# Opening hypergraph block: a larger contiguous run of unsplit fp32 chunks, a single incidence scratch until the graph layer drains, and later layer-norm steps

A Trainium2 kernel in raw Bass, reviewed for correctness before it was run.

## The reference

~~~python
import numpy as np
import jax
import jax.numpy as jnp
def _softmax(x, axis=-1):
    return jax.nn.softmax(x, axis=axis)
def _gelu(x):
    return jax.nn.gelu(x, approximate=True)
def _silu(x):
    return jax.nn.silu(x)
def _sigmoid(x):
    return jax.nn.sigmoid(x)
def _layernorm(x, axis=-1, eps=1e-05):
    m = jnp.mean(x, axis=axis, keepdims=True)
    v = jnp.var(x, axis=axis, keepdims=True)
    return (x - m) / jnp.sqrt(v + eps)
def _scatter_add(tgt, idx, src, axis=0):
    return tgt.at[idx].add(src)
def _segment_sum(src, seg, n):
    return jax.ops.segment_sum(src, seg, n)
kernel_name = 'mk_adj_preln_d2_adj_r2_7ed9c2'
def setup_inputs(seed: int=0):
    np.random.seed(seed)
    _w = jnp.asarray
    def _rec_inputs():
        import jax
        import jax.numpy as jnp
        _gk = jax.random.key(seed)
        x = 7.22e-05 + 1 * jax.random.normal(jax.random.fold_in(_gk, 1), (4096, 256), jnp.float32)
        _a = jax.random.bernoulli(jax.random.fold_in(_gk, 2), 0.000488281, (4096, 4096))
        _a = jnp.logical_or(_a, jnp.eye(4096, dtype=bool))
        _af = _a.astype(jnp.float32)
        _af = _af * jax.random.uniform(jax.random.fold_in(_gk, 3), (4096, 4096), jnp.float32, 0.05, 1)
        adj = _af
        return (x, adj)
    x, adj = _rec_inputs()
    def _L0_gnn_setup():
        import jax, jax.numpy as jnp
        import numpy as np
        N, NFEAT, NHID = (8192, 256, 256)
        def _gc_layer(x, adj, W):
            support = adj @ x
            h = jnp.concatenate([x, support], axis=1)
            return h @ W
        key = jax.random.key(seed)
        k1, k2, k3, k4 = jax.random.split(key, 4)
        x = jax.random.normal(k1, (N, NFEAT), dtype=jnp.float32)
        adj = jax.random.uniform(k2, (N, N), dtype=jnp.float32)
        stdv1 = 1.0 / np.sqrt(NHID)
        W1 = jax.random.uniform(k3, (2 * NFEAT, NHID), dtype=jnp.float32, minval=-stdv1, maxval=stdv1)
        W2 = jax.random.uniform(k4, (2 * NHID, NHID), dtype=jnp.float32, minval=-stdv1, maxval=stdv1)
        return {'x': x, 'adj': adj, 'W1': W1, 'W2': W2}
    _L0_gnn_all = _L0_gnn_setup()
    _L0_gnn_in = {k: v for k, v in _L0_gnn_all.items() if k in ('W1', 'W2')}
    del _L0_gnn_all
    def _L1_gnn_setup():
        import jax, jax.numpy as jnp
        import numpy as np
        N = 4096
        D = 256
        EPS = 1e-12
        key = jax.random.key(seed)
        k1, k2 = jax.random.split(key)
        cur = jax.random.normal(k1, (N, D), dtype=jnp.float32)
        incidence_m = jax.random.normal(k2, (N, N), dtype=jnp.float32)
        return {'cur': cur, 'incidence_m': incidence_m}
    _L1_gnn_all = _L1_gnn_setup()
    _L1_gnn_in = {k: v for k, v in _L1_gnn_all.items() if k in ()}
    del _L1_gnn_all
    return {'x': x, 'adj': adj, 'L0_gnn_W1': _L0_gnn_in['W1'], 'L0_gnn_W2': _L0_gnn_in['W2']}
def reference(x, adj, L0_gnn_W1, L0_gnn_W2):
    import jax
    import jax.numpy as jnp
    def _L0_gnn_ref(x, adj, W1, W2):
        import jax, jax.numpy as jnp
        import numpy as np
        N, NFEAT, NHID = (8192, 256, 256)
        def _gc_layer(x, adj, W):
            support = adj @ x
            h = jnp.concatenate([x, support], axis=1)
            return h @ W
        h = jax.nn.relu(_gc_layer(x, adj, W1))
        h = jax.nn.relu(_gc_layer(h, adj, W2))
        return h
    def _L1_gnn_ref(cur, incidence_m):
        import jax, jax.numpy as jnp
        import numpy as np
        N = 4096
        D = 256
        EPS = 1e-12
        mask = incidence_m > 0
        head = jax.lax.stop_gradient(mask.astype(incidence_m.dtype))
        head = head / jnp.maximum(jnp.sqrt(jnp.sum(head * head, axis=-1, keepdims=True)), EPS)
        inc = incidence_m + head
        edge_fea = inc @ cur
        edge_degree = jnp.sum(inc, axis=-1, keepdims=True)
        return edge_fea / edge_degree
    h = jnp.maximum(_layernorm(x, axis=-1), 0.0)
    x = x + _L0_gnn_ref(h, adj, L0_gnn_W1, L0_gnn_W2)
    h = jnp.maximum(_layernorm(x, axis=-1), 0.0)
    x = x + _L1_gnn_ref(h, adj)
    return x
_drawn_inputs = setup_inputs
def setup_inputs(seed=0):
    import zlib
    import numpy as np
    out = dict(_drawn_inputs(seed))
    spreads = {}
    factors = {}
    for name, (base, spread) in spreads.items():
        noise = np.random.default_rng([zlib.crc32(name.encode()), seed]).standard_normal(out[name].shape)
        drawn = base * np.exp(spread * noise) if base else spread * noise
        out[name] = jnp.asarray(drawn.astype(out[name].dtype))
    for name, factor in factors.items():
        out[name] = (out[name] * factor).astype(out[name].dtype)
    return out
~~~

## The kernel before

This version passed the check below.

Parts that the change does not touch are left out, as marked.

~~~python
import concourse.bass as bass
from concourse import mybir
from contextlib import ExitStack
P = 128
N = 4096
D = 256
K = D // P
BW = 512
NB = N // BW
IT = BW // P
CT = 2
CW = CT * BW
NC = N // (P * CT)
RING, RING_MORE = 4, 4
HI_RING = 4
LO_RING, LO_MORE = 2, 2
LN_EPS = 1e-5
NORM_EPS = 1e-12
GRAPH_1, GRAPH_2, HYPER = range(3)
WA_1, WB, WA_2 = range(3)
HI, LO = range(2)
WHOLE = range(1, NC, 2)
WHOLE_FIRST = range(NC // 2 - 1, NC - 2, 2)
TAKE = 1
MAKE = 3
SPLIT_MADE, SPLIT_MADE_HI = 5, 7
STATS, ROOT, RSTD = 5, 7, 7
NORM, SPLIT_NORM = 9, 9
WA_AT = (4, 9)
FOLD = 2
COUNT, COUNT_TAKE = 10, 14
FINISH = 9
LN_STEPS = 6
LN_HEAD = NB // 2
def gnn_kernel(nc, adj_t, x_rows, x_cols, w, out, h_mem, g_mem, x1_mem, rn_mem, rd_mem):
    f32, f32r = mybir.dt.float32, mybir.dt.float32r
    ALU, ACT = mybir.AluOpType, mybir.ActivationFunctionType
    with ExitStack() as ctx:
        def sb(name, shape, dt=f32, where=ctx):
            return where.enter_context(nc.sbuf_tensor(name, shape, dt))
        def sem(name):
            return ctx.enter_context(nc.semaphore(name))
        with ExitStack() as graph_only:
            g_lo_1 = sb("g_lo1", [P, N // P, D], f32r, graph_only)
        raw_more = sb("raw_more", [P, RING_MORE, CW])
        lo_more = sb("lo_more", [P, LO_MORE, CW], f32r)
        step_more = sb("step_more", [P, CW])
        rd_row = sb("rd_row", [P, CW])
        g_lo = [sb("g_lo0", [P, N // P, D], f32r), g_lo_1]
        with ExitStack() as head_only:
            x_all = sb("x_all", [P, NB, IT, D], f32, head_only)
        with ExitStack() as graph_only:
            g_hi_1 = sb("g_hi1", [P, N // P, D], f32r, graph_only)
        g_whole = sb("g_whole", [P, N // P, D])
        g_hi = [sb("g_hi0", [P, N // P, D], f32r), g_hi_1]
        raw = sb("raw", [P, RING, CW])
        hi = sb("hi", [P, HI_RING, CW], f32r)
        lo = sb("lo", [P, LO_RING, CW], f32r)
        w_hi = sb("w_hi", [P, 3, K, D], f32r)
        w_lo = sb("w_lo", [P, 3, K, D], f32r)
        xblk = sb("xblk", [P, K, BW])
        nat = sb("nat", [P, IT, D])
        acc = sb("acc", [P, CW])
        ident = sb("ident", [P, P])
        ones = sb("ones", [P, 2])
        ones_r = sb("ones_r", [P, 2], f32r)
        stats = sb("stats", [P, 2 * IT, 6])
        mv = sb("mv", [P, 2 * IT, 2])
        nmean2 = sb("nmean2", [P, 2 * IT])
        var = sb("var", [P, 2 * IT])
        root = sb("root", [P, 2 * IT])
        quot = sb("quot", [P, 2 * IT])
        rstd = sb("rstd", [P, 2 * IT])
        shift = sb("shift", [P, 2 * IT])
        cnt = sb("cnt", [P, N // P])
        rsum = sb("rsum", [P, N // P])
        col_a = sb("col_a", [P, N // P])
        col_b = sb("col_b", [P, N // P])
# ... lines 79 to 89 left out
        main = ctx.enter_context(nc.psum_tensor("main", [P, 2, K, BW], f32))
        turned = ctx.enter_context(nc.psum_tensor("turned", [P, K, BW], f32))
        made = ctx.enter_context(nc.psum_tensor("made", [P, IT, D], f32))
        turned_of = [turned[:, :, :], main[:, 0, :, :]]
        made_of = [made[:, :, :], main[:, 1, :, :].rearrange("p k (t d) -> p (k t) d", d=D)]
        raw_full = [sem(f"raw_full{r}") for r in range(RING + RING_MORE)]
        inc_ready = sem("inc_ready")
        hi_ready = sem("hi_ready")
        lo_ready = sem("lo_ready")
# ... lines 99 to 143 left out
        def blocks(eng, one):
            for layer in (GRAPH_1, GRAPH_2, HYPER):
                for b in range(2):
                    one(NB * layer + b, layer, b, b)
# ... lines 148 to 151 left out
        def is_first(q):
            return isinstance(q, int) and q == 0
        def is_at(q, number):
            return isinstance(q, int) and q == number
        def before(q, layer, b):
            if isinstance(b, int) and b == 0:
                return layer - 1, NB - 1
            return layer, b - 1
        def tiles(b):
            return bass.ds(b * IT, IT)
        W_ORDER = [(1, WB), (0, WA_1), (2, WA_2), (3, WB)]
        w_raw = [xblk[:, n, :].rearrange("p (k d) -> p k d", k=K) for n in range(2)]
        w_raw += [nat[:, 2 * n:2 * n + 2, :] for n in range(2)]
        def whole(q, layer, c):
            return layer == HYPER and c in (WHOLE_FIRST if is_at(q, 2 * NB) else WHOLE)
        def split_list(q, layer):
            return [c for c in range(NC) if not whole(q, layer, c)]
        def splits(q, layer, c):
            here = sum(not whole(q, layer, a) for a in range(c))
            if layer != HYPER or is_at(q, 2 * NB):
                return q * NC + here
            return (q - (2 * NB + 1)) * (NC - len(WHOLE)) + (2 * NB + 1) * NC - len(WHOLE_FIRST) + here
        def chunk_before(q, layer, c, back):
            if c >= back:
                return q, layer, c - back
            return q - 1, before(q, layer, b_of(q, layer))[0], c - back + NC
        def b_of(q, layer):
            return q - NB * layer
        def ring_of(layer):
            return RING + RING_MORE if layer == HYPER else RING
        def raw_at(layer, c):
            r = c % ring_of(layer)
            return raw[:, r, :] if r < RING else raw_more[:, r - RING, :]
        def wait_raw(eng, q, layer, c):
            ring = ring_of(layer)
            loads = 16 * (c // ring + 1)
            if layer != HYPER:
                eng.wait_ge(raw_full[c % ring], q * (16 * NC // ring) + loads)
            else:
                if c % ring < RING:
                    loads += 2 * NB * (16 * NC // RING)
                eng.wait_ge(raw_full[c % ring], (q - 2 * NB) * (16 * NC // ring) + loads)
        def lo_ring(layer):
            return LO_RING + LO_MORE if layer == HYPER else LO_RING
        def lo_at(q, layer, c):
            r = slot(q, layer, c, lo_ring(layer))
            return lo[:, r, :] if r < LO_RING else lo_more[:, r - LO_RING, :]
        def lo_free(q, layer, c):
            n = split_list(q, layer).index(c)
            if is_at(q, 2 * NB) and n < LO_RING:
                return last_of_slot(q, layer, c, LO_RING)
            if is_at(q, 2 * NB) and n < LO_RING + LO_MORE:
                return q * NC
            return last_of_slot(q, layer, c, lo_ring(layer))
        def last_of_slot(q, layer, c, ring):
            n = split_list(q, layer).index(c) - ring
            if n >= 0:
                return q * NC + (split_list(q, layer)[n] + 1)
            was = before(q, layer, b_of(q, layer))[0]
            return (q - 1) * NC + (split_list(q - 1, was)[n] + 1)
        def slot(q, layer, c, ring):
            return split_list(q, layer).index(c) % ring
        @block.sync
        def _(sp):
            def load_chunk(layer, b, c):
                sp.dma_start(raw_at(layer, c), adj_t[b, c, :, :]).then_inc(raw_full[c % ring_of(layer)], 16)
            for i in range(LN_HEAD):
                sp.dma_start(x_all[:, 2 * i:2 * i + 2, :, :], x_rows[2 * i:2 * i + 2, :, :, :].rearrange(
                    "b p t d -> p b t d")).then_inc(x_loaded[i], 16)
            for c in range(RING):
                load_chunk(GRAPH_1, 0, c)
            for b in range(NB):
# ... lines 224 to 229 left out
            def one(q, layer, b, half):
                for c in range(NC):
                    if is_first(q) and c < RING:
                        continue
                    new = is_at(q, 2 * NB) and RING <= c < RING + RING_MORE
                    back = RING if is_at(q, 2 * NB) and c < RING else ring_of(layer)
                    old_q, old_layer, old_c = chunk_before(q, layer, c, back)
                    if new:
                        sp.wait_ge(chunk_done, q * NC)
                    elif whole(old_q, old_layer, old_c):
                        sp.wait_ge(chunk_done, old_q * NC + (old_c + 1))
                    else:
                        sp.wait_ge(hi_ready, splits(old_q, old_layer, old_c + 1))
                        sp.wait_ge(lo_ready, splits(old_q, old_layer, old_c + 1))
                    load_chunk(layer, b, c)
            blocks(sp, one)
        @block.gpsimd
        def _(pool):
# ... lines 248 to 254 left out
            def load_h(q, layer, b, k):
                if not (is_first(q) and k == 0):
                    pool.wait_ge(h_used, q * K + k)
                pool.dma_start(h_old[:, :, :].bitcast(f32), h_mem[layer, b, k, :, :, :]).then_inc(h_loaded, 16)
# ... lines 259 to 266 left out
            def load_x_cols(b):
                if not is_at(b, 0):
                    pool.wait_ge(made_done, b + 2 * NB)
                load_xblk(x_cols[b, :, :])
# ... lines 271 to 333 left out
            def last(b, half, more):
                load_xblk(x1_mem[b, :, :])
                spread(rd_row[:, 0:BW], rd_mem, b, rd_loaded)
                if more:
                    pool.wait_ge(inc_ready, b * NC + NC)
                    spread(rn_row[:, half, :], rn_mem, b + 2, rn_loaded[half])
                pool.wait_ge(xblk_ready, b + (NB + 1))
# ... lines 341 to 350 left out
        def _(act):
# ... lines 352 to 357 left out
                act.wait_ge(var_ready, n)
                nc.scalar.activation(root[:, 0:width], var[:, 0:width], ACT.Sqrt).then_inc(root_ready, 1)
            def g_hi_from(source, dest, b):
                nc.scalar.activation(dest[:, tiles(b), :], source, ACT.Copy).then_inc(g_hi_ready, 1)
            def head_norm(i):
                ln_root(i + 1, 2 * IT)
                act.wait_ge(rstd_ready, i + 1)
                for b in range(2):
                    for t in range(IT):
                        n = b * IT + t
                        ins = nc.scalar.activation(x_all[:, 2 * i + b, t, :], x_all[:, 2 * i + b, t, :], ACT.Relu,
                                                   bias=shift[:, n:n + 1], scale=rstd[:, n:n + 1])
                    ins.then_inc(normed, 1)
            def head_h(b):
                act.wait_ge(turned_done, b + 1)
                if b >= 2:
                    act.wait_ge(head_stored[b % 2], 32 * (b // 2))
                    act.wait_ge(made_done, b - 1)
                nc.scalar.activation(hi[:, b % 2, :], turned_of[b % 2], ACT.Copy).then_inc(h_hi_ready, 1)
            def head_g(b):
                act.wait_ge(made_done, b + 1)
                g_hi_from(made_of[b % 2], g_hi[0], b)
            act.wait_ge(const_step, 2)
            nc.scalar.activation(ones_r[:, :], ones[:, :], ACT.Copy).then_inc(ones_ready, 1)
            split_w(0)
            head_norm(0)
            split_w(1)
            split_w(2)
            for i in range(LN_HEAD):
                head_h(2 * i)
                head_h(2 * i + 1)
                if i + 1 < LN_HEAD:
                    head_norm(i + 1)
                head_g(2 * i)
                head_g(2 * i + 1)
            split_w(3)
            for half in range(2):
                act.wait_ge(head_stored[half], 32 * NB // 2)
            def after_graph_1(c, q, b, half):
                if c == TAKE:
                    act.wait_ge(chunk_done, q * NC)
                    if not is_at(q, 1):
                        act.wait_ge(h_stored, (q - 1) * 16)
                        act.wait_ge(made_done, q + (NB - 1))
                    nc.scalar.activation(h_new[:, HI, :, :], main[:, half, :, :], ACT.Relu).then_inc(h_hi_ready, 1)
                if c == SPLIT_MADE_HI:
                    act.wait_ge(made_done, q + NB)
                    g_hi_from(made[:, :, :], g_hi[1], b)
            def after_graph_2(c, q, b, half):
                if c == ROOT:
                    ln_root(q - NB + LN_HEAD, IT)
                if c == NORM:
                    act.wait_ge(rstd_ready, q - NB + LN_HEAD)
                    if is_at(q, NB + 1):
                        act.wait_ge(cols_done, NB)
                    else:
                        act.wait_ge(g_lo_ready, q + (NB - 1))
                        act.wait_ge(g_stored, (q - (NB + 1)) * 16)
                    for t in range(IT):
                        ins = nc.scalar.activation(nat[:, t, :], made[:, t, :], ACT.Relu,
                                                   bias=shift[:, t:t + 1], scale=rstd[:, t:t + 1])
                    ins.then_inc(normed, 1)
                    act.wait_ge(normed, q)
                    g_hi_from(nat[:, :, :], g_hi[0], b)
            def after_counts(c, q, dest, b):
                if c == COUNT_TAKE:
                    act.wait_ge(cols_done, q)
                    nc.scalar.activation(dest[:, tiles(b)], turned[:, 0, 0:2 * IT:2], ACT.Copy).then_inc(cols_taken, 1)
            def take_row(number):
                act.wait_ge(row_turned, number)
                if number > 1:
                    act.wait_ge(row_stored, 16 * (number - 1))
                nc.scalar.activation(row[:, 0:P], turned[0:N // P, 0, 0:P], ACT.Copy).then_inc(row_ready, 1)
            def split_chunk(q, layer, c):
                if layer == HYPER:
                    act.wait_ge(inc_ready, (q - 2 * NB) * NC + (c + 1))
                else:
                    wait_raw(act, q, layer, c)
                if not (is_first(q) and c < HI_RING):
                    act.wait_ge(chunk_done, last_of_slot(q, layer, c, HI_RING))
                nc.scalar.activation(hi[:, slot(q, layer, c, HI_RING), :], raw_at(layer, c), ACT.Copy
                                     ).then_inc(hi_ready, 1)
            def one(q, layer, b, half):
                for c in range(NC):
                    if not whole(q, layer, c):
                        split_chunk(q, layer, c)
                    if not is_first(q):
                        was, last_b = before(q, layer, b)
                        if was == GRAPH_1:
                            after_graph_1(c, q, last_b, 1 - half)
                            after_counts(c, q, cnt, last_b)
                        if was == GRAPH_2:
                            after_graph_2(c, q, last_b, 1 - half)
                            after_counts(c, q, rsum, last_b)
                    if is_at(q, NB) and c == NC - 1:
                        act.wait_ge(cols_step, 1)
                        nc.scalar.activation(col_b[:, :], col_a[:, :], ACT.Sqrt).then_inc(norm_root, 1)
                    if is_at(q, NB + 1) and c == 5:
                        take_row(1)
                    if is_at(q, 2 * NB + 1) and c == 3:
                        take_row(2)
            blocks(act, one)
        @block.vector
        def _(dve):
            def lo_of(dest, value, high, relu=False):
                if relu:
                    return nc.vector.scalar_tensor_tensor(out=dest, in0=value, scalar=0.0, in1=high.bitcast(f32),
                                                          op0=ALU.max, op1=ALU.subtract)
                return nc.vector.tensor_tensor(dest, value, high.bitcast(f32), ALU.subtract)
            def split_w(n):
                dve.wait_ge(w_hi_ready, n + 1)
                lo_of(w_lo[:, W_ORDER[n][1], :, :], w_raw[n], w_hi[:, W_ORDER[n][1], :, :]).then_inc(w_lo_ready, 1)
            def ln_sums(sources, at=0):
                for t, source in enumerate(sources):
                    ins = nc.vector.bn_stats(stats[:, at + t, :], source)
                return ins
            def ln_stats(sums, n, width):
                step = (n - 1) * LN_STEPS
# ... lines 476 to 501 left out
            def head_sums(b):
                return ln_sums([x_all[:, b, t, :] for t in range(IT)], b % 2 * IT)
            def head_h(b):
                dve.wait_ge(h_hi_ready, b + 1)
# ... lines 506 to 512 left out
            ln_stats(head_sums(1), 1, 2 * IT)
            ln_rstd(1, 2 * IT)
            for n in range(3):
                split_w(n)
            for i in range(LN_HEAD):
                more = i + 1 < LN_HEAD
                if more:
                    dve.wait_ge(x_loaded[i + 1], 16)
                    dve.wait_ge(normed, 2 * i + 2)
                    head_sums(2 * i + 2)
                    ln_stats(head_sums(2 * i + 3), i + 2, 2 * IT)
                head_h(2 * i)
                head_h(2 * i + 1)
                if more:
                    ln_rstd(i + 2, 2 * IT)
                head_g(2 * i)
                head_g(2 * i + 1)
            split_w(3)
            def sum_chunk(q, layer, c):
                chunk = raw_at(layer, c)
                if not (is_first(q) and c == 0):
                    dve.wait_ge(acc_step, q * NC + c)
                dest = acc[:, :]
                if c == NC - 1:
                    dest = acc_end[layer]
                    if not is_first(q):
                        dve.wait_ge(cols_done, q)
                    if is_at(q, NB):
                        dve.wait_ge(h_stored, 16 * NB)
                if layer == GRAPH_1 and c == 0:
                    ins = nc.vector.tensor_scalar(dest, chunk, 0.0, None, ALU.is_gt)
                elif layer == GRAPH_1:
                    ins = nc.vector.scalar_tensor_tensor(out=dest, in0=chunk, scalar=0.0, in1=acc[:, :],
                                                         op0=ALU.is_gt, op1=ALU.add)
                elif c == 0:
                    ins = nc.vector.tensor_copy(dest, chunk)
                else:
                    ins = nc.vector.tensor_tensor(dest, acc[:, :], chunk, ALU.add)
                ins.then_inc(acc_step, 1)
            def fold(q, was):
                dve.wait_ge(acc_step, q * NC)
                nc.vector.tensor_tensor(folded[was], acc_end[was][:, 0:BW], acc_end[was][:, BW:CW],
                                        ALU.add).then_inc(fold_ready, 1)
            def split_chunk(q, layer, c):
                if not (is_first(q) and c < LO_RING):
                    dve.wait_ge(chunk_done, lo_free(q, layer, c))
                dve.wait_ge(hi_ready, splits(q, layer, c + 1))
                lo_of(lo_at(q, layer, c), raw_at(layer, c),
                      hi[:, slot(q, layer, c, HI_RING), :]).then_inc(lo_ready, 1)
            def incidence(q, c, half):
                scale = rn_row[:, half, :].rearrange("p (a n) -> p a n", a=1).broadcast_to([P, CT, BW])
                if is_at(q, 2 * NB) and c == 0:
                    dve.wait_ge(acc_step, q * NC)
                elif is_at(q, 2 * NB) and c == 1:
                    dve.wait_ge(chunk_done, q * NC)
                else:
                    dve.wait_ge(inc_ready, (q - 2 * NB) * NC + (c - 1))
                nc.vector.scalar_tensor_tensor(
                    out=(acc, step_more)[c % 2][:, :].rearrange("p (t n) -> p t n", t=CT),
                    in0=raw_at(HYPER, c).rearrange("p (t n) -> p t n", t=CT), scalar=0.0, in1=scale,
                    op0=ALU.is_gt, op1=ALU.mult).then_inc(acc_step, 1)
            def add_incidence(q, c):
                dve.wait_ge(acc_step, q * NC + (c + 1))
                nc.vector.tensor_tensor(raw_at(HYPER, c), raw_at(HYPER, c), (acc, step_more)[c % 2][:, :],
                                        ALU.add).then_inc(inc_ready, 1)
            def behind(q, layer, c):
                old_q, old_layer, old_c = chunk_before(q, layer, c, 1)
                if old_layer == HYPER:
                    add_incidence(old_q, old_c)
                old_q, old_layer, old_c = chunk_before(q, layer, c, 2)
                if old_layer == HYPER and not whole(old_q, old_layer, old_c):
                    split_chunk(old_q, old_layer, old_c)
            def after_graph_1(c, q, b, half):
                if c == TAKE:
                    dve.wait_ge(h_hi_ready, q + NB)
                    lo_of(h_new[:, LO, :, :], main[:, half, :, :], h_new[:, HI, :, :],
                          relu=True).then_inc(h_lo_ready, 1)
                if c == SPLIT_MADE:
                    dve.wait_ge(g_hi_ready, q + NB)
                    lo_of(g_lo[1][:, tiles(b), :], made[:, :, :], g_hi[1][:, tiles(b), :]).then_inc(g_lo_ready, 1)
            def after_graph_2(c, q, b, half):
                if c == TAKE:
                    dve.wait_ge(chunk_done, q * NC)
                    dve.wait_ge(xblk_loaded, (q - NB) * 16)
                    nc.vector.scalar_tensor_tensor(out=xblk[:, :, :], in0=main[:, half, :, :], scalar=0.0,
                                                   in1=xblk[:, :, :], op0=ALU.max, op1=ALU.add
                                                   ).then_inc(xblk_ready, 1)
                if c == STATS:
                    dve.wait_ge(made_done, q + NB)
                    ln_stats(ln_sums([made[:, t, :] for t in range(IT)]), q - NB + LN_HEAD, IT)
                if c == RSTD:
                    ln_rstd(q - NB + LN_HEAD, IT)
                if c == SPLIT_NORM:
                    dve.wait_ge(g_hi_ready, q + NB)
                    lo_of(g_lo[0][:, tiles(b), :], nat[:, :, :], g_hi[0][:, tiles(b), :]).then_inc(g_lo_ready, 1)
            def after_hyper(q, half):
                dve.wait_ge(chunk_done, q * NC)
                dve.wait_ge(rd_loaded, (q - 2 * NB) * 16)
                scale = rd_row[:, 0:BW].rearrange("p (a n) -> p a n", a=1).broadcast_to([P, K, BW])
                result = nat[:, :, :].rearrange("p t d -> p (t d)").rearrange("p (k n) -> p k n", k=K)
                nc.vector.tensor_tensor(result, main[:, half, :, :], scale, ALU.mult).then_inc(product, 1)
                dve.wait_ge(product, q - 2 * NB)
                dve.wait_ge(xblk_loaded, (q - NB) * 16)
                nc.vector.tensor_tensor(xblk[:, :, :], result, xblk[:, :, :], ALU.add).then_inc(xblk_ready, 1)
            def norms():
                dve.wait_ge(norm_root, 1)
                nc.vector.reciprocal(rn[:, :], col_b[:, :]).then_inc(cols_step, 1)
                dve.wait_ge(cols_step, 2)
                nc.vector.tensor_tensor(rn[:, :], rn[:, :], col_a[:, :], ALU.mult).then_inc(cols_step, 1)
                dve.wait_ge(cols_step, 3)
                nc.vector.tensor_tensor(rn[:, :], rn[:, :], col_b[:, :], ALU.add).then_inc(cols_step, 1)
                dve.wait_ge(cols_step, 4)
                nc.vector.tensor_scalar(rn[:, :], rn[:, :], 0.5, NORM_EPS, ALU.mult, ALU.max).then_inc(cols_step, 1)
                dve.wait_ge(cols_step, 5)
                nc.vector.reciprocal(rn[:, :], rn[:, :]).then_inc(cols_step, 1)
            def degrees():
                dve.wait_ge(cols_taken, 2 * NB)
                nc.vector.tensor_tensor(col_a[:, :], cnt[:, :], rn[:, :], ALU.mult).then_inc(cols_step, 1)
                dve.wait_ge(cols_step, 7)
                nc.vector.tensor_tensor(col_a[:, :], col_a[:, :], rsum[:, :], ALU.add).then_inc(cols_step, 1)
                dve.wait_ge(cols_step, 8)
                nc.vector.reciprocal(rdeg[:, :], col_a[:, :]).then_inc(cols_step, 1)
            def one(q, layer, b, half):
                for c in range(NC):
                    wait_raw(dve, q, layer, c)
                    if layer == HYPER:
                        if c == 0:
                            loads = 1 if isinstance(b, int) else None
                            if loads:
                                dve.wait_ge(rn_loaded[half], 16)
                            else:
                                dve.wait_ge(rn_loaded[half], (b - half) * 8 + 16)
                        incidence(q, c, half)
                        behind(q, layer, c)
                    else:
                        sum_chunk(q, layer, c)
                        split_chunk(q, layer, c)
                    if not is_first(q):
                        was, last_b = before(q, layer, b)
                        if was == GRAPH_1:
                            after_graph_1(c, q, last_b, 1 - half)
                        if was == GRAPH_2:
                            after_graph_2(c, q, last_b, 1 - half)
                        if was != HYPER and c == FOLD:
                            fold(q, was)
                        if was == HYPER and c == FINISH:
                            after_hyper(q, 1 - half)
                    if is_at(q, NB) and c == NC - 2:
                        dve.wait_ge(cols_taken, NB)
                        nc.vector.tensor_scalar(col_a[:, :], cnt[:, :], NORM_EPS * NORM_EPS, None,
                                                ALU.max).then_inc(cols_step, 1)
                    if is_at(q, NB) and c == NC - 1:
                        norms()
                    if is_at(q, 2 * NB) and c == NC - 1:
                        degrees()
            blocks(dve, one)
            behind(3 * NB, HYPER, 0)
            after_hyper(3 * NB, 1)
        @block.tensor
        def _(pe):
            def three(dest, stationary, moving, start, stop):
                nc.tensor.matmul(dest, stationary[HI], moving[HI], start=start, stop=False)
                nc.tensor.matmul(dest, stationary[LO], moving[HI], start=False, stop=False)
                return nc.tensor.matmul(dest, stationary[HI], moving[LO], start=False, stop=stop)
            def times_wb(dest, h):
                for t in range(IT):
                    for k in range(K):
                        ins = three(dest[:, t, :], [part[:, k, t * P:(t + 1) * P] for part in h],
                                    (w_hi[:, WB, k, :], w_lo[:, WB, k, :]), k == 0, k == K - 1)
                ins.then_inc(made_done, 1)
            def head_turn(b):
                pe.wait_ge(normed, b + 1)
                for t in range(IT):
                    for k in range(K):
                        ins = nc.tensor.transpose(turned_of[b % 2][:, k, t * P:(t + 1) * P],
                                                  x_all[:, b, t, k * P:(k + 1) * P], ident[:, :])
                ins.then_inc(turned_done, 1)
            def head_times(b):
                pe.wait_ge(h_lo_ready, b + 1)
                if b >= 2:
                    pe.wait_ge(g_lo_ready, b - 1)
                times_wb(made_of[b % 2], [part[:, b % 2, :].rearrange("p (k n) -> p k n", k=K)
# ... lines 695 to 714 left out
            def sum_columns(q, was):
                pe.wait_ge(fold_ready, q)
                if not is_at(q, 1):
                    pe.wait_ge(cols_taken, q - 1)
                if is_at(q, NB + 1):
                    pe.wait_ge(row_ready, 1)
                for t in range(IT):
# ... lines 722 to 728 left out
            def after_graph_1(c, q):
                if c == MAKE:
                    if is_at(q, 1):
                        pe.wait_ge(w_lo_ready, 4)
                    pe.wait_ge(h_lo_ready, q + NB)
# ... lines 734 to 744 left out
            def one(q, layer, b, half):
                if layer == GRAPH_1 and is_first(q):
                    pe.wait_ge(g_lo_ready, NB)
                elif not (isinstance(q, int) and q < 2):
                    if layer == GRAPH_1 or is_at(q, NB) or is_at(q, NB + 1):
                        pe.wait_ge(h_lo_ready, q + (NB - 1))
                    else:
                        pe.wait_ge(xblk_ready, q - (NB + 1))
                if isinstance(b, int) and b == 0 and layer:
                    pe.wait_ge(g_lo_ready, (layer + 1) * NB - 1)
                at = layer % 2
                for c in range(NC):
                    if isinstance(b, int) and b == 0 and layer and c * CT == (NB - 1) * IT:
                        pe.wait_ge(g_lo_ready, (layer + 1) * NB)
                    ends = c == NC - 1
                    if whole(q, layer, c):
                        if is_at(q, 2 * NB) or is_at(q, 2 * NB + 1):
                            pe.wait_ge(g_loaded[c * CT // IT], 16)
                        pe.wait_ge(inc_ready, (q - 2 * NB) * NC + (c + 1))
                        for s in range(CT):
                            for f in range(K):
                                ins = nc.tensor.matmul(main[:, half, f, :],
                                                       g_whole[:, c * CT + s, f * P:(f + 1) * P],
                                                       raw_at(layer, c)[:, s * BW:(s + 1) * BW],
                                                       start=c + s == 0, stop=ends and s == CT - 1)
                    else:
                        pe.wait_ge(hi_ready, splits(q, layer, c + 1))
                        pe.wait_ge(lo_ready, splits(q, layer, c + 1))
                        parts = (hi[:, slot(q, layer, c, HI_RING), :], lo_at(q, layer, c))
                        for s in range(CT):
                            for f in range(K):
                                g = [m[at][:, c * CT + s, f * P:(f + 1) * P] for m in (g_hi, g_lo)]
                                ins = three(main[:, half, f, :], g,
                                            [part[:, s * BW:(s + 1) * BW] for part in parts],
                                            c + s == 0, ends and s == CT - 1)
                    ins.then_inc(chunk_done, 1)
                    if layer != HYPER and c in WA_AT:
                        times_wa(q, layer, half, WA_AT.index(c))
                    if not is_first(q):
                        was, last_b = before(q, layer, b)
                        if was == GRAPH_1:
                            after_graph_1(c, q)
                        if was == GRAPH_2:
                            after_graph_2(c, q)
                        if was != HYPER and c == COUNT:
                            sum_columns(q, was)
                    if is_at(q, NB + 1) and c == 1:
                        turn_cols(rn, 6, 1)
                    if is_at(q, 2 * NB + 1) and c == 1:
                        turn_cols(rdeg, 9, 2)
            blocks(pe, one)
def kernel(x, adj, L0_gnn_W1, L0_gnn_W2):
# ... lines 797 to 801 left out
    arrays = {
        "adj_t": adj.reshape(NB, BW, NC, CT, P).transpose(0, 2, 4, 3, 1).reshape(NB, NC, P, CW),
        "x_rows": x.reshape(NB, IT, P, D).transpose(0, 2, 1, 3),
        "x_cols": x.reshape(NB, BW, K, P).transpose(0, 3, 2, 1).reshape(NB, P, K * BW),
# ... lines 806 to 809 left out
    ins = [nc.dram_tensor(name, a.shape, f32, kind="ExternalInput").ap() for name, a in arrays.items()]
    out = nc.dram_tensor("out", (NB, P, K * BW), f32, kind="ExternalOutput").ap()
    h_mem = nc.dram_tensor("h_mem", (2, NB, K, P, 2, BW), f32, kind="Internal").ap()
    g_mem = nc.dram_tensor("g_mem", (NB, P, IT, D), f32, kind="Internal").ap()
    x1_mem = nc.dram_tensor("x1_mem", (NB, P, K * BW), f32, kind="Internal").ap()
    rn_mem = nc.dram_tensor("rn_mem", (NB, BW), f32, kind="Internal").ap()
    rd_mem = nc.dram_tensor("rd_mem", (NB, BW), f32, kind="Internal").ap()
    gnn_kernel(nc, *ins, out, h_mem, g_mem, x1_mem, rn_mem, rd_mem)
    result = run_bass_kernel_spmd(nc, [arrays], core_ids=[0]).results[0]["out"]
    return np.ascontiguousarray(result.reshape(NB, P, K, BW).transpose(0, 3, 2, 1)).reshape(N, D)
~~~

## The change

The first block of the hypergraph layer overlaps with the tail of the second graph layer, so its schedule is tuned separately. Eight contiguous chunks whose `g` blocks are already available now go to the tensor engine as whole fp32, which takes split work off the scalar and vector engines. The first four incidence steps run through `acc` alone, each added before the next is computed, so the vector engine need not wait for the memory under `step_more` to be released. The vector engine's layer-norm steps for the last graph block move to later chunks of that block to suit the new balance.

~~~diff
--- before.py
+++ after.py
@@ -19,14 +19,15 @@
 GRAPH_1, GRAPH_2, HYPER = range(3)
 WA_1, WB, WA_2 = range(3)
 HI, LO = range(2)
 WHOLE = range(1, NC, 2)
-WHOLE_FIRST = range(NC // 2 - 1, NC - 2, 2)
+WHOLE_FIRST = range(3 * NC // 8, NC - NC // NB)
 TAKE = 1
 MAKE = 3
 SPLIT_MADE, SPLIT_MADE_HI = 5, 7
 STATS, ROOT, RSTD = 5, 7, 7
 NORM, SPLIT_NORM = 9, 9
+STATS_HYPER, ROOT_HYPER, RSTD_HYPER, NORM_HYPER, SPLIT_NORM_HYPER = 7, 7, 9, 9, 12
 WA_AT = (4, 9)
 FOLD = 2
 COUNT, COUNT_TAKE = 10, 14
 FINISH = 9
@@ -403,11 +404,12 @@
                 if c == SPLIT_MADE_HI:
                     act.wait_ge(made_done, q + NB)
                     g_hi_from(made[:, :, :], g_hi[1], b)
             def after_graph_2(c, q, b, half):
-                if c == ROOT:
+                late = is_at(q, 2 * NB)
+                if c == (ROOT_HYPER if late else ROOT):
                     ln_root(q - NB + LN_HEAD, IT)
-                if c == NORM:
+                if c == (NORM_HYPER if late else NORM):
                     act.wait_ge(rstd_ready, q - NB + LN_HEAD)
                     if is_at(q, NB + 1):
                         act.wait_ge(cols_done, NB)
                     else:
@@ -558,28 +560,31 @@
                     dve.wait_ge(chunk_done, lo_free(q, layer, c))
                 dve.wait_ge(hi_ready, splits(q, layer, c + 1))
                 lo_of(lo_at(q, layer, c), raw_at(layer, c),
                       hi[:, slot(q, layer, c, HI_RING), :]).then_inc(lo_ready, 1)
+            def step_at(q, c):
+                return acc[:, :] if c % 2 == 0 or is_at(q, 2 * NB) and c < RING else step_more[:, :]
             def incidence(q, c, half):
                 scale = rn_row[:, half, :].rearrange("p (a n) -> p a n", a=1).broadcast_to([P, CT, BW])
                 if is_at(q, 2 * NB) and c == 0:
                     dve.wait_ge(acc_step, q * NC)
-                elif is_at(q, 2 * NB) and c == 1:
+                elif is_at(q, 2 * NB) and c == RING + 1:
                     dve.wait_ge(chunk_done, q * NC)
+                elif is_at(q, 2 * NB) and c <= RING:
+                    dve.wait_ge(inc_ready, c)
                 else:
                     dve.wait_ge(inc_ready, (q - 2 * NB) * NC + (c - 1))
                 nc.vector.scalar_tensor_tensor(
-                    out=(acc, step_more)[c % 2][:, :].rearrange("p (t n) -> p t n", t=CT),
+                    out=step_at(q, c).rearrange("p (t n) -> p t n", t=CT),
                     in0=raw_at(HYPER, c).rearrange("p (t n) -> p t n", t=CT), scalar=0.0, in1=scale,
                     op0=ALU.is_gt, op1=ALU.mult).then_inc(acc_step, 1)
             def add_incidence(q, c):
                 dve.wait_ge(acc_step, q * NC + (c + 1))
-                nc.vector.tensor_tensor(raw_at(HYPER, c), raw_at(HYPER, c), (acc, step_more)[c % 2][:, :],
+                nc.vector.tensor_tensor(raw_at(HYPER, c), raw_at(HYPER, c), step_at(q, c),
                                         ALU.add).then_inc(inc_ready, 1)
             def behind(q, layer, c):
-                old_q, old_layer, old_c = chunk_before(q, layer, c, 1)
-                if old_layer == HYPER:
-                    add_incidence(old_q, old_c)
+                if not (is_at(q, 2 * NB) and c <= RING):
+                    add_incidence(*chunk_before(q, layer, c, 1)[::2])
                 old_q, old_layer, old_c = chunk_before(q, layer, c, 2)
                 if old_layer == HYPER and not whole(old_q, old_layer, old_c):
                     split_chunk(old_q, old_layer, old_c)
             def after_graph_1(c, q, b, half):
@@ -596,14 +601,15 @@
                     dve.wait_ge(xblk_loaded, (q - NB) * 16)
                     nc.vector.scalar_tensor_tensor(out=xblk[:, :, :], in0=main[:, half, :, :], scalar=0.0,
                                                    in1=xblk[:, :, :], op0=ALU.max, op1=ALU.add
                                                    ).then_inc(xblk_ready, 1)
-                if c == STATS:
+                late = is_at(q, 2 * NB)
+                if c == (STATS_HYPER if late else STATS):
                     dve.wait_ge(made_done, q + NB)
                     ln_stats(ln_sums([made[:, t, :] for t in range(IT)]), q - NB + LN_HEAD, IT)
-                if c == RSTD:
+                if c == (RSTD_HYPER if late else RSTD):
                     ln_rstd(q - NB + LN_HEAD, IT)
-                if c == SPLIT_NORM:
+                if c == (SPLIT_NORM_HYPER if late else SPLIT_NORM):
                     dve.wait_ge(g_hi_ready, q + NB)
                     lo_of(g_lo[0][:, tiles(b), :], nat[:, :, :], g_hi[0][:, tiles(b), :]).then_inc(g_lo_ready, 1)
             def after_hyper(q, half):
                 dve.wait_ge(chunk_done, q * NC)
@@ -641,8 +647,10 @@
                             if loads:
                                 dve.wait_ge(rn_loaded[half], 16)
                             else:
                                 dve.wait_ge(rn_loaded[half], (b - half) * 8 + 16)
+                        if is_at(q, 2 * NB) and 0 < c <= RING:
+                            add_incidence(q, c - 1)
                         incidence(q, c, half)
                         behind(q, layer, c)
                     else:
                         sum_chunk(q, layer, c)
~~~

## The check

The check is the build for the chip, then a run in the instruction-level simulator with its race detector on. The run must end, and the outputs must be finite and agree with the reference within bounds. The ways it can end:

A. it passes
B. a data race: two accesses to the same memory (SBUF, PSUM or DRAM) that nothing orders, a PSUM bank conflict among them
C. a semaphore race: a wait that different increments can meet, or an increment or clear that is not ordered with a wait and can change what the wait sees
D. deadlock or hang: instructions wait on each other for ever, whether the build finds the cycle, the simulator stops, or the run times out
E. NaN or inf turns up in an output or on the way
F. wrong values: finite, but they differ from the reference by more than the check allows
G. a read of memory that was never written or still holds another tile's data, or an access out of bounds
H. the build refuses the kernel: no space, an operand or instruction that the hardware rules do not allow, or a check of the builder such as low-precision accumulation
I. the chip stops the program with an error

## The review, before the run

Constants: NC = 16, NB = 8, RING = 4, and the block in question is q = 16. `WHOLE_FIRST` was 7, 9, 11, 13 and is now 6..13. The split list at q = 16 becomes [0,1,2,3,4,5,14,15].

**Split counts.** `splits(16, HYPER, 16)` is 256+8 = 264. `splits(17, HYPER, 0)` is 272−8 = 264, so the count is continuous.

**hi and lo rings.**
- Eight entries keep four-slot phase into q = 17. Its first four entries follow chunks 4, 5, 14, 15, in slots 0..3.
- `lo_free` gives chunks 0 and 1 the waits 255 and 256, and chunks 2 and 3 the wait 256 that frees `lo_more`.
- Chunks 4, 5, 14, 15 wait for 257..260. All match the last reader of the slot.

**Raw ring.**
- Chunk 14 replaces whole chunk 6, so SP waits `chunk_done` 263. Chunk 15 waits 264.
- q = 17 chunks 0..5 replace whole 8..13 and wait 265..270. Chunks 6 and 7 replace split 14 and 15.
- `whole(old_q, ...)` receives the integer 16 here, so the right list is chosen.

**`acc` and `step_more`.**
- For c = 1..4, `add_incidence(q, c - 1)` waits for `acc_step` 256+c, then raises `inc_ready` to c. `incidence` waits `inc_ready` ≥ c before it rewrites `acc`. RAW and WAR are both covered.
- c = 4 uses `acc` by parity, and its add runs in `behind` at c = 5.
- c = 5 is the first use of `step_more`, which lies over `g_lo_1`, and it waits `chunk_done` 256.
- c = 6 rewrites `acc` after `inc_ready` 5, which is add(4). c = 7 rewrites `step_more` after 6.
- q = 17 finishes chunk 15 from `step_more`, as `step_at` says.
- `[::2]` on the three-element tuple yields (q, c). No add is skipped or doubled: 0..3 come from the new call and 4..15 from `behind`.

**Early start.** add(0) and incidence(1) now run before graph 2 has drained. They touch only a freshly loaded raw chunk, `rn_row` and `acc`. Tensor-engine work from graph 2 reads hi and lo, not raw, so nothing needs the old wait. `TAKE` still waits for 256 at c = 1.

**Layer norm.**
- STATS at vector c = 7 needs `made_done` 24. The visible `MAKE` slot suggests PE chunk 3, whose lo comes at vector c = 5.
- ROOT on ACT c = 7 needs only STATS. RSTD at c = 9 needs only ROOT. NORM at ACT c = 9 needs only RSTD, the `g_lo_ready` 23 of the block before and older stores.
- SPLIT_NORM at c = 12 needs `g_hi_ready` 24. PE waits for `g_lo_ready` 24 before chunk 14, the first chunk using block 7.

**Deadlock.**
- Vector c = 14 is now the first trip that depends on PE chunk 6, through SP.
- PE 6 needs `inc_ready` 7, given at vector c = 7, and `g_loaded[3]`. Even if the loads of `g_whole` follow the last `g` store, that store needs NORM, which does not depend on PE 6.
- PE 13 needs `inc_ready` 14, given at vector c = 14.
- `degrees()` needs ACT's c = 14 count take. That needs `inc_ready` 15, raised earlier in the same vector trip, and PE's column sum after chunk 10.
- The splits of 14 and 15 happen at q = 17, c = 0 and 1. Their hi copies are ready by then, and the raw loads for those trips need only chunks 8 and 9. No cycle.

**PSUM and numerics.** Chunk 0 still starts the group and chunk 15 ends it. STATS and NORM reads of `made` are ordered by `rstd_ready`. fp32 chunks in the same accumulation already existed, and more of them do not lose precision.

**Least trust.** The `g_whole` loads on the pool queue are not shown. Old and new lists need the same blocks 3..6. However, the old list held one chunk per block and the new one holds two. Code that loops over `WHOLE_FIRST` to issue loads would load each block twice and race with PE. A loop over blocks is more natural, because all eight are needed at q = 17.

Chances: A 87%, B 4%, C 1%, D 4%, E 0.5%, F 1.5%, G 1%, H 0.5%, I 0.5%.

Forecast: A.

## The result

The version passed the check.

## An earlier try

An earlier version of this change failed with a data race:

~~~text
RaceCondition: Single-core race (core 0)
WRITE(acc) without proper synchronization with prior op WRITE(acc) which is DVE instruction #801, but this WRITE is only synchronized with DVE instructions through #800.
Prior Instruction I-3986 : DVE TensorScalarPtr wait:S[inc_ready]>=3 out=[dt.float32@acc_set:[[1024, 128], [1, 1024]]] in=[dt.float32@raw_set+3072:[[4096, 128], [1, 1024]], 0, dt.float32@rn_row_set:[[1024, 128], [0, 2], [1, 512]]] op0=AluOpType.is_gt reverse0=False op1=AluOpType.mult reverse1=False apply_transpose=False is_tensor_scalar_addr=False is_scalar_tensor_tensor=True is_tensor_tensor_scan=False negate_second_output=False  update:S[acc_step]++1
Current Instruction I-3992 : DVE TensorScalarPtr wait:S[inc_ready]>=3 out=[dt.float32@acc_set:[[1024, 128], [1, 1024]]] in=[dt.float32@raw_more_set:[[4096, 128], [1, 1024]], 0, dt.float32@rn_row_set:[[1024, 128], [0, 2], [1, 512]]] op0=AluOpType.is_gt reverse0=False op1=AluOpType.mult reverse1=False apply_transpose=False is_tensor_scalar_addr=False is_scalar_tensor_tensor=True is_tensor_tensor_scan=False negate_second_output=False  update:S[acc_step]++1
~~~

From that version to this one:

~~~diff
--- before.py
+++ after.py
@@ -563,32 +563,32 @@
                       hi[:, slot(q, layer, c, HI_RING), :]).then_inc(lo_ready, 1)
             def step_at(q, c):
                 return acc[:, :] if c % 2 == 0 or is_at(q, 2 * NB) and c < RING else step_more[:, :]
             def incidence(q, c, half):
                 scale = rn_row[:, half, :].rearrange("p (a n) -> p a n", a=1).broadcast_to([P, CT, BW])
                 if is_at(q, 2 * NB) and c == 0:
                     dve.wait_ge(acc_step, q * NC)
                 elif is_at(q, 2 * NB) and c == RING + 1:
                     dve.wait_ge(chunk_done, q * NC)
-                elif is_at(q, 2 * NB) and c < RING:
+                elif is_at(q, 2 * NB) and c <= RING:
                     dve.wait_ge(inc_ready, c)
                 else:
                     dve.wait_ge(inc_ready, (q - 2 * NB) * NC + (c - 1))
                 nc.vector.scalar_tensor_tensor(
                     out=step_at(q, c).rearrange("p (t n) -> p t n", t=CT),
                     in0=raw_at(HYPER, c).rearrange("p (t n) -> p t n", t=CT), scalar=0.0, in1=scale,
                     op0=ALU.is_gt, op1=ALU.mult).then_inc(acc_step, 1)
             def add_incidence(q, c):
                 dve.wait_ge(acc_step, q * NC + (c + 1))
                 nc.vector.tensor_tensor(raw_at(HYPER, c), raw_at(HYPER, c), step_at(q, c),
                                         ALU.add).then_inc(inc_ready, 1)
             def behind(q, layer, c):
-                if not (is_at(q, 2 * NB) and c < RING):
+                if not (is_at(q, 2 * NB) and c <= RING):
                     add_incidence(*chunk_before(q, layer, c, 1)[::2])
                 old_q, old_layer, old_c = chunk_before(q, layer, c, 2)
                 if old_layer == HYPER and not whole(old_q, old_layer, old_c):
                     split_chunk(old_q, old_layer, old_c)
             def after_graph_1(c, q, b, half):
                 if c == TAKE:
                     dve.wait_ge(h_hi_ready, q + NB)
                     lo_of(h_new[:, LO, :, :], main[:, half, :, :], h_new[:, HI, :, :],
                           relu=True).then_inc(h_lo_ready, 1)
@@ -642,19 +642,19 @@
                 for c in range(NC):
                     wait_raw(dve, q, layer, c)
                     if layer == HYPER:
                         if c == 0:
                             loads = 1 if isinstance(b, int) else None
                             if loads:
                                 dve.wait_ge(rn_loaded[half], 16)
                             else:
                                 dve.wait_ge(rn_loaded[half], (b - half) * 8 + 16)
-                        if is_at(q, 2 * NB) and 0 < c < RING:
+                        if is_at(q, 2 * NB) and 0 < c <= RING:
                             add_incidence(q, c - 1)
                         incidence(q, c, half)
                         behind(q, layer, c)
                     else:
                         sum_chunk(q, layer, c)
                         split_chunk(q, layer, c)
                     if not is_first(q):
                         was, last_b = before(q, layer, b)
                         if was == GRAPH_1:
~~~

## Which parts matter

Each of these was run through the same check:

- the change without its part at lines 23 to 23 (from `WHOLE_FIRST = range(NC // 2 - 1, NC - 2, 2)`) of the kernel before: passed the check
- the change without its part at lines 566 to 571 (from `elif is_at(q, 2 * NB) and c == 1:`) of the kernel before: failed with a data race ("RaceCondition: Single-core race (core 0) / WRITE(acc) without proper synchronization with prior op READ(acc) which is DVE instruction #796, but this WRITE is only synchronized with DVE instructions through #794. / Prior Instruction I-3974 : DVE TensorTensor wait:S[acc_step]>=258 out=[dt.float32@raw_set+1024:[[4096, 128], [1, 1024]]] in=[dt.float32@raw_set+1024:[[4096, 128], [1, 1024]], dt.float32@acc_set:[[1024, 128], [1, 1024]]] op=AluOpType.add  update:S[inc_ready]++1")

## Why

NC is 16, NB is 8 and RING is 4, so the changed block is q = 16.

**One scratch for chunks 0 to 3.** At q = 16 `step_at` gives `acc` for chunks 0 to 4, where the old code alternated `acc` with `step_more`. Alternation let `incidence(c)` run before `add(c - 1)`. With a single buffer the add must come first, and the next write must wait for it.

Three lines do this for c = 1 to 4:
- `if is_at(q, 2 * NB) and 0 < c <= RING: add_incidence(q, c - 1)` puts the add first.
- The add waits for `acc_step` at 256 + c, so its step has been written.
- `elif is_at(q, 2 * NB) and c <= RING: dve.wait_ge(inc_ready, c)` holds the next write until that add has read.

**The bound.** The last trip in the new order is c = RING, not c = RING - 1. Chunk 3 uses `acc` by the exception in `step_at`, and chunk 4 uses it by parity. They are neighbours on one buffer, so c = 4 still needs the add-first order.

The earlier try had `c < RING` in all three places. There `incidence(4)` fell to the else branch and waited for 0 * 16 + 3, the same `inc_ready` ≥ 3 as `incidence(3)`. The report shows that pair: `raw_set+3072` is 3 × 1024, chunk 3, and `raw_more_set` at offset 0 is chunk 4. Both write `acc`.

In code order, `add(3)` also came after `incidence(4)` there. It would have added chunk 4's step to chunk 3. The detector stopped first, so wrong values were not run.

**The wait value.** The run without lines 566 to 571 restored the `c - 1` wait and the parity output, while the adds kept `step_at` and the new order. `incidence(2)` then waited for `inc_ready` ≥ 1, which `add(0)` already gives. The reported read, with `raw_set+1024` and `acc_step` ≥ 258, is `add(1)`. Running on one in-order engine did not satisfy the detector. The output was reverted along with the waits, so this run does not isolate the wait alone, though the reported pair is the one the wait orders.

**Back to two buffers.** At c = 5 `step_more` is first written, after `chunk_done` 256. The order matters because `step_more` lies where `g_lo_1` was, and graph 2 reads `g_lo_1`; by then the vector engine has already waited for the same value at `TAKE`, c = 1. It needs no `inc_ready`, since nothing in this layer has touched `step_more` yet. `behind` at c = 5 then issues `add(4)`, and `incidence(6)` waits for `inc_ready` ≥ 5 before it reuses `acc`. Each add is issued once: 0 to 3 by the new call, 4 to 15 by `behind`.

**More whole chunks.** `WHOLE_FIRST` becomes 6 to 13, eight chunks, leaving eight split ones. `splits` uses `len(WHOLE_FIRST)`, so q = 17 starts at 272 - 8 = 264, the total that q = 16 reaches. Eight is a multiple of the four-slot rings, so the `n - ring` lookup in `last_of_slot` finds the right chunk across the block edge. A count of seven would leave nine split chunks: the first chunk of q = 17 would wait for list entry 5, in slot 1, while entry 8 holds slot 0 (not run).

The range ends before 14, so it uses blocks 3 to 6 of `g_whole`, the same blocks as before. Chunks 14 and 15, which use block 7, stay split. The run with the old list also passed, so the single-scratch scheme does not depend on the new one.

**Layer norm.** STATS and ROOT share c = 7, RSTD and NORM share c = 9, and the split is at c = 12. Each step whose code is shown waits on its semaphore, and all precede chunk 14, where the tensor engine waits for `g_lo_ready` 24. No run left this part out.

**Not settled.** The `g_whole` loads and `ln_rstd` are in lines left out, so the passing run, not the text, vouches for them. Which of the three bounds alone would have failed was not run either.

## On a chip

The pass does not show how the block is timed on the chip or how accurate the unsplit fp32 matmuls are there; on that accuracy nothing shown speaks. The skill page "VectorE: DVE Perf Modes" reports stale same-engine reads on trn2 when no semaphore stands between the operations, so a wait such as the one on `acc_step` between `incidence(0)` and `add(0)`, which follow each other directly at q = 16, is needed on hardware too, and the code has it.

## The review in hindsight

The forecast was right. The deciding step was "`incidence` waits `inc_ready` ≥ c before it rewrites `acc`. RAW and WAR are both covered", followed by "c = 4 uses `acc` by parity, and its add runs in `behind` at c = 5". It carried the check past the four special chunks to the one where exception and parity meet, which is where the earlier try failed.

The review also checked that eight split entries "keep four-slot phase into q = 17" and that old and new lists need the same `g_whole` blocks.

Its least-trusted place was a reasonable choice, since those loads are not visible. The runs point elsewhere: the bound `c <= RING`, and the `inc_ready` wait reverted together with the output buffer, are what broke when altered. The review proved both correct but did not name them as the fragile part.

## What to carry to other kernels

When a two-buffer alternation is replaced by one buffer for the first few trips, work out the trip where the rule changes back: the first trip under the old rule may still land on the buffer that the last exceptional trip used. If it does, the bound on the order and the bound on the wait must reach that trip, even if the bound on the buffer choice stops one earlier. With one buffer, each rewrite must wait for the reader just before it, not the one two back, even when both run on the same engine.
